# A change to a kernel

A Trainium2 kernel in raw Bass. Each change is traced through the code before it is run; then its result is given, and at the end why.

## The inputs

From the reference program:

~~~python
kernel_name = 'mk_hybrid_d1_jaxref_r8_8d0e67'
~~~

The reference program's inputs, by name, type and shape:

~~~text
L0_attn_a_x: float32 [1, 2048, 256]
L0_attn_a_Wq: float32 [256, 256]
L0_attn_a_Wk: float32 [64, 256]
L0_attn_a_Wv: float32 [64, 256]
L0_attn_a_Wo: float32 [256, 256]
L0_attn_a_bo: float32 [256]
L0_attn_a_q_norm_w: float32 [16]
L0_attn_a_k_norm_w: float32 [16]
L0_attn_b_Wa: float32 [256, 256]
L0_attn_b_Wx: float32 [256, 256]
L0_attn_b_ba: float32 [256]
L0_attn_b_bx: float32 [256]
L0_attn_b_Lam: float32 [256]
L0_ffn_gate_weight: float32 [64, 256]
L0_ffn_Wg: float32 [64, 176, 256]
L0_ffn_Wu: float32 [64, 176, 256]
L0_ffn_Wd: float32 [64, 256, 176]
L0_ffn_Sg: float32 [352, 256]
L0_ffn_Su: float32 [352, 256]
L0_ffn_Sd: float32 [256, 352]
~~~

## The kernel

This version passes the check below. Parts that the changes do not touch are left out, as marked.

~~~python
from contextlib import ExitStack
import numpy as np
import concourse.bass as bass
from concourse import mybir
F32 = mybir.dt.float32
BF16 = mybir.dt.bfloat16
U32 = mybir.dt.uint32
I32 = mybir.dt.int32
ALU = mybir.AluOpType
ACT = mybir.ActivationFunctionType
AX = mybir.AxisListType
P = 128
T, C = 2048, 256
NT = T // P
CT = 4
NC = NT // CT
# ... lines 17 to 23 left out
E, M, CAP, TOPK, NGRP, TOPG = 64, 176, 96, 6, 8, 3
# ... lines 25 to 29 left out
EU = 8
SPARE, SPARE2 = 10, 4
EX = SPARE + SPARE2
RING = EX + EU
WF = CH * 2 * M + 2 * C
EH = 4
NH = E // EH
# ... lines 37 to 42 stand in the diff
QR = 24
BIG, YBIG = 8192.0, 16384.0
GATES = (0, 2, 1, 3)
ZW = 688
VW = 32
LN_EPS, RMS_EPS = 1e-5, 1e-6
ALL, FIRST, LAST = (0, CT), (0, CT // 2), (CT // 2, CT)
def constants():
    p = np.arange(P)
    ident = np.eye(P)
    before = (p[:, None] < p[None, :]) * 1.0
    neg = np.where(p[:, None] > p[None, :], -1e30, 0.0)
    wide = np.zeros((P, 2 * P))
    wide[:, P] = 1.0
    tail = np.where(p[:, None] > np.arange(NT)[None, :], np.exp(-SOFT_CAP), 0.0)
# ... lines 58 to 66 stand in the diff
    for name, a in zip(("ident", "before", "neg", "wide", "tail", "base", "lastv", "ycode", "ybase", "tok"), parts):
        where[name] = (at, at + a.shape[1])
        at += a.shape[1]
    inv = 1.0 / 10000.0 ** (np.arange(0, D, 2, dtype=np.float32) / np.float32(D))
    freqs = np.outer(np.arange(T, dtype=np.float32), inv.astype(np.float32))
    cs = np.stack([np.cos(freqs), np.sin(freqs)], 1).astype(np.float32)
    cs = cs.reshape(NT, P, 2, D // 2).transpose(1, 2, 0, 3)
    return np.concatenate(parts, 1).astype(np.float32), where, np.ascontiguousarray(cs)
def chunks_in(buffer, chunks):
    return len(range(buffer, chunks, NXP))
def hybrid_kernel(nc, x_d, wqkv_d, wo_d, bo_d, nw_d, gate_d, wgu_d, wd_d, sgu_d, sd_d, wab_d, bab_d,
                  const_d, cs_d, out_d, where):
    with ExitStack() as whole:
        def sem(name):
            return whole.enter_context(nc.semaphore(name))
        def keep(name, shape, dt=F32):
            return whole.enter_context(nc.sbuf_tensor(name, shape, dt))
        buf_d = [nc.dram_tensor(f"expert_in{f}", [E * CAP, RW], F32).ap() for f in range(2)]
        y_d = [nc.dram_tensor(f"expert_out{f}", [YROWS, C], F32).ap() for f in range(2)]
        buf_e = [b.rearrange("(e s) c -> s e c", s=CAP) for b in buf_d]
        xn_d = nc.dram_tensor("normed", [T, C], F32).ap()
        PS = whole.enter_context(nc.psum_tensor("PS", [P, 8, 512], F32))
        X = keep("X", [P, NT, C])
# ... lines 90 to 101 left out
        WovT = keep("WovT", [E, T])
# ... lines 103 to 122 left out
        shared_space = keep("shared_space", [P, NT * QK * D])
        qk = shared_space[:].rearrange("p (t h d) -> p t h d", t=NT, h=QK)
# ... lines 125 to 129 left out
        def const(name):
            return consts[:, where[name][0]:where[name][1]]
        x_loaded = [sem(f"x_loaded{c}") for c in range(NC)]
        c_loaded, w_loaded, r_loaded, bo_loaded, wo_loaded, presets, zero_ready = map(
            sem, ("c_loaded", "w_loaded", "r_loaded", "bo_loaded", "wo_loaded", "presets", "zero_ready"))
        xna_ready, xnaT_psum, xnaT_ready, qkv_psum, qkv_copied, ones_ready, sums_psum, vrep_ready = map(
            sem, ("xna_ready", "xnaT_psum", "xnaT_ready", "qkv_psum", "qkv_copied", "ones_ready", "sums_psum", "vrep_ready"))
        early_exps, early_sel, early_tw, early_tanh = map(sem, ("early_exps", "early_sel", "early_tw", "early_tanh"))
        bab_loaded, wab_loaded = map(sem, ("bab_loaded", "wab_loaded"))
        tails_psum, tails_ready, parts_ready, spare_psum, spare_taken = map(
            sem, ("tails_psum", "tails_ready", "parts_ready", "spare_psum", "spare_taken"))
        scores_ready, tanh_done, exp_done, probs_used, av_copied = map(
            sem, ("scores_ready", "tanh_done", "exp_done", "probs_used", "av_copied"))
        cleared, weights2_loaded, out_stored, paused = map(sem, ("cleared", "weights2_loaded", "out_stored", "paused"))
        rows_ready, rowsT_psum, rowsT_ready, logits_psum, shifted_ready, exps_ready = map(
            sem, ("rows_ready", "rowsT_psum", "rowsT_ready", "logits_psum", "shifted_ready", "exps_ready"))
        sel_ready, place_psum, placed, routed, tw_ready, tw_psum, last_taken, wov_copied = map(
            sem, ("sel_ready", "place_psum", "placed", "routed", "tw_ready", "tw_psum", "last_taken", "wov_copied"))
        shared_psum, shared_tanh, shared_act, shared_out, shared_added = map(
            sem, ("shared_psum", "shared_tanh", "shared_act", "shared_out", "shared_added"))
        dispatched = [sem(f"dispatched{i}") for i in range(NXP)]
        stored = [sem(f"stored{i}") for i in range(NXP)]
        last_index, last_rows, last_stored = map(sem, ("last_index", "last_rows", "last_stored"))
        ring_ld = [sem(f"ring_loaded{x}") for x in range(RING)]
        x_ld = [sem(f"expert_inputs{i}") for i in range(2)]
# ... lines 155 to 160 stand in the diff
        o95_loaded, ov_psum, ov_added, results_free, combined, stats_ready = map(
            sem, ("o95_loaded", "ov_psum", "ov_added", "results_free", "combined", "stats_ready"))
        normals_ready = sem("normals_ready")
        row_tile, recur_tile, half_rows, half_routed = map(sem, ("row_tile", "recur_tile", "half_rows", "half_routed"))
        xr_ready, xrT_psum, xrT_ready, gates_psum, gates_tanh, decay_ready = map(
            sem, ("xr_ready", "xrT_psum", "xrT_ready", "gates_psum", "gates_tanh", "decay_ready"))
        root_ready, input_ready, state_ready, state_psum, x3_ready, lam_abs, lam_exp = map(
            sem, ("root_ready", "input_ready", "state_ready", "state_psum", "x3_ready", "lam_abs", "lam_exp"))
        def bcast(ap, axis, shape):
            return ap.unsqueeze(axis).to_broadcast(shape)
        def row_statistics(dve, c, tiles=ALL):
            lo, hi = tiles
            for r in range(lo, hi):
                dve.bn_stats(st[:, r, :], X[:, c * CT + r, :])
# ... lines 175 to 193 left out
        def normed(dve, c, r, dst):
            return dve.tensor_scalar(dst, X[:, c * CT + r, :], mv[:, r, 0:1], rstd[:, r:r + 1], ALU.subtract, ALU.mult)
        def shifted(dve, lg, tiles=ALL):
            lo, hi = tiles
            dve.tensor_reduce(red[:, lo:hi], lg, AX.X, ALU.max)
            dve.drain()
            return dve.tensor_tensor(ex[:, lo:hi, :], lg, bcast(red[:, lo:hi], 2, [P, hi - lo, E]), ALU.subtract)
        def best_experts(dve, tiles=ALL):
            lo, hi = tiles
            dve.tensor_reduce(gs[:, lo:hi, 0:NGRP], ex[:, lo:hi, :].rearrange("p r (g e) -> p r g e", g=NGRP), AX.X, ALU.max)
            dve.tensor_reduce(rsum[:, lo:hi], ex[:, lo:hi, :], AX.X, ALU.add)
# ... lines 205 to 243 left out
        def slot_values(dve, k, tiles=ALL):
# ... lines 245 to 247 left out
            dve.scalar_tensor_tensor(nv, sl, CAP - 1.5, selb[:, lo:hi, :], ALU.is_lt, ALU.mult)
            dve.tensor_tensor(vl, bcast(const("base"), 1, [P, hi - lo, E]), sl, ALU.subtract)
# ... lines 250 to 252 left out
            dve.tensor_copy(xp[b][:, lo:hi, VCOL], const("ycode")[:, CT * c + lo:CT * c + hi])
        def overflow(dve, tiles=ALL):
            lo, hi = tiles
            dve.tensor_tensor(tw[:, lo:hi, E:2 * E], selb[:, lo:hi, :], nov[:, lo:hi, :], ALU.subtract)
# ... lines 257 to 263 left out
        def overflow_weights(dve, k, tiles=ALL):
# ... lines 265 to 267 left out
            dve.tensor_tensor(over, over, bcast(const("tok")[:, CT * c + lo:CT * c + hi], 2, [P, hi - lo, E]), ALU.mult)
            return dve.tensor_tensor(tw[:, lo:hi, 0:E], wsel[:, lo:hi, :], xp[b][:, lo:hi, C:C + E], ALU.subtract)
        def tile_counts(pe, bank, tiles=ALL):
            lo, hi = tiles
            for r in range(lo, hi):
                for j in range(lo, r + 1):
                    pe.matmul(PS[:, bank, r * E:(r + 1) * E], onesb[:] if j < r else tri[:], selb[:, j, :],
                              start=(j == lo), stop=(j == r), skip_group_check=True)
            for j in range(lo, hi):
                last = pe.matmul(PS[:, bank, CT * E:(CT + 1) * E], onesb[:], selb[:, j, :], start=(j == lo), stop=(j == hi - 1),
                                 skip_group_check=True)
            return last
        def dispatch_rows(pool, k, paced=None, pause=None, last_slot=None, tiles=ALL):
# ... lines 281 to 286 left out
            for r in range(*tiles):
                if last_slot and r == CT - 1:
                    last_slot(f)
                for j in range(TOPK):
                    if paced:
                        pool.wait_ge(exp_done, paced[0] + ((r - tiles[0]) * TOPK + j) // paced[1])
                    pool.indirect_dma_start(
                        out=buf_d[f], out_offset=bass.IndirectOffsetOnAxis(ap=didx[b][:, r, j:j + 1], axis=0),
                        in_=xp[b][:, r, :], in_offset=None, bounds_check=E * CAP - 1, oob_is_err=False)\
                        .then_inc(dispatched[b], 16)
                    if pause is not None:
# ... lines 298 to 301 left out
        def store_normed(sp, k):
            sp.wait_ge(rows_ready, k + 1)
            sp.dma_start(xn_d.rearrange("(i p) c -> p i c", p=P)[:, (k % NC) * CT:(k % NC + 1) * CT, :],
                         xp[k % NXP][:, :, 0:C]).then_inc(stored[k % NXP], 16)
        with ExitStack() as ctx:
# ... lines 307 to 312 left out
            sha = sb("sha", [P, NT])
            nw = sb("nw", [P, 2, D])
            cs = sb("cs", [P, 2, NT, D // 2])
            rot = sb("rot", [P, 2, 2, NT, D])
            negm = sb("negm", [P, P], BF16)
            sta_ = sb("sta_", [P, NT, 6])
            mva = sb("mva", [P, NT, 2])
            vea = sb("vea", [P, NT])
            rsa = sb("rsa", [P, NT])
            nta = sb("nta", [P, NT])
# ... lines 323 to 329 left out
            KT = sb("KT", [NPART * D, G, T], BF16)
            V = sb("V", [P, G, NT, VW])
            tails = sb("tails", [P, G, NT])
# ... lines 333 to 343 left out
            UNITS = [(CT * c, CT) for c in range(NC - 1)] + [(CT * K0 + r0, r1 - r0) for r0, r1 in (FIRST, LAST)]
            NU = len(UNITS)
            STEPS = [t0 + n if n == CT else (t0 + n) // 2 for t0, n in UNITS]
            def first_step(u, g):
                return G * sum(STEPS[:u]) + g * STEPS[u] if u < NU else G * sum(STEPS)
# ... lines 349 to 356 left out
            route_at = (dict(rows=11, logits=14, exps=18, shared=(18, 34, 40), place=24, over=42, down=43),
# ... lines 358 to 367 left out
            def _(sp):
                xt = x_d.rearrange("(i p) c -> p i c", p=P)
                sp.dma_start(X[:, 0:CT, :], xt[:, 0:CT, :]).then_inc(x_loaded[0], 16)
                sp.dma_start(consts[:], const_d).then_inc(c_loaded, 16)
                sp.dma_start(wqkv[:], wqkv_d).then_inc(w_loaded, 16)
                for c in range(1, NC):
                    sp.dma_start(X[:, CT * c:CT * (c + 1), :], xt[:, CT * c:CT * (c + 1), :]).then_inc(x_loaded[c], 16)
                sp.dma_start(cs[:], cs_d).then_inc(r_loaded, 16)
                sp.dma_start(nw[:], nw_d).then_inc(r_loaded, 16)
                sp.dma_start(bo[:], bo_d).then_inc(bo_loaded, 16)
                sp.dma_start(wo[:], wo_d).then_inc(wo_loaded, 16)
                for dst, src in ((wgate, gate_d), (sgu, sgu_d), (sd, sd_d)):
                    sp.dma_start(dst[:], src).then_inc(weights2_loaded, 16)
                sp.wait_ge(zero_ready, 1)
                sp.wait_ge(x_loaded[NC - 1], 16)
                for f in range(2):
                    for table, width in ((buf_d[f], 2 * RW), (y_d[f], ZW)):
                        flat = table.rearrange("r c -> (r c)").rearrange("(p n z) -> p n z", p=P, z=width)
                        sp.dma_start(flat, zero[:, 0:width].unsqueeze(1).to_broadcast([P, flat.shape[1], width])).then_inc(cleared, 16)
                for k in range(K0):
                    store_normed(sp, k)
                sp.wait_ge(cleared, 64)
# ... lines 390 to 401 left out
            def _(pe):
# ... lines 403 to 427 left out
                pe.wait_ge(qkv_copied, NT)
# ... lines 429 to 733 left out
            def _(dve):
# ... lines 735 to 897 left out
                def take_over(k):
                    bank = spare_bank()
                    dve.tensor_copy(WovT[:, CW * k:CW * (k + 1)], PS[0:E, bank, :])
                    dve.tensor_reduce(runlast[:, 1:2], PS[E:2 * E, bank, :], AX.X, ALU.max).then_inc(spare_taken, 1)
# ... lines 902 to 904 left out
                def shared_add(k):
                    for i in range(2):
                        bank = spare_bank()
                        xc = X[:, CT * k + 2 * i:CT * k + 2 * i + 2, :].rearrange("p r n -> p (r n)")
                        dve.tensor_tensor(xc, xc, PS[:, bank, :], ALU.add).then_inc(spare_taken, 1)
# ... lines 910 to 913 left out
                for b in range(NXP):
                    dve.memset(xp[b][:, :, VCOL + 1:RW], 0.0)
# ... lines 916 to 918 left out
                dve.tensor_copy(identb[:], const("ident"))
                dve.tensor_copy(negm[:], const("neg"))
                dve.tensor_copy(tri[:], const("before"))
                statistics(CT, NT)
                normalize(1)
                dve.scalar_tensor_tensor(sha[:, CT:NT], mva[:, CT:NT, 0], -1.0, rsa[:, CT:NT], ALU.mult, ALU.mult).then_inc(normals_ready, 1)
                dve.wait_ge(r_loaded, 32)
                for q in range(2):
                    for half_, (kind, sign) in ((0, (0, 1.0)), (1, (0, 1.0)), (0, (1, 1.0)), (1, (1, -1.0))):
                        src = half_ if kind == 0 else 1 - half_
                        dve.scalar_tensor_tensor(rot[:, q, kind, :, half_ * hd:(half_ + 1) * hd], cs[:, kind, :, :], sign,
                                                 nw[:, q, src * hd:(src + 1) * hd].unsqueeze(1).to_broadcast([P, NT, hd]),
# ... lines 931 to 934 left out
                for group in (0, 1):
                    for a in FIRST_HEADS[group]:
# ... lines 937 to 942 left out
                def take_tails():
                    bank = spare_bank()
                    dve.tensor_copy(tails[:], PS[:, bank, 0:G * NT].rearrange("p (g n) -> p g n", g=G)).then_inc(spare_taken, 1)
# ... lines 946 to 1067 left out
        WGU = keep("WGU", [P, EU, CH, 2 * M])
        WD_space = keep("WD_space", [P, EU * 2 * C])
        WD = WD_space[0:MH, :].rearrange("p (e m c) -> p e m c", e=EU, m=2)
        XE = keep("XE", [CAP, 2, EH, RW])
        XT = keep("XT", [P, 2, EH, CH, CAP])
        gth = keep("gth", [MH, 2, 2 * CAP])
        gta = keep("gta", [MH, 2 * CAP])
        ha = keep("ha", [MH, 2, 2, CAP])
        ob = keep("ob", [CAP, EU, C])
        wslot = keep("wslot", [CAP, 4, EH])
        yidx = keep("yidx", [CAP, 4, EH], U32)
# ... lines 1079 to 1085 stand in the diff
            if x >= EX:
                return WGU[:, x - EX, :, :], WD[:, x - EX, :, :]
            space, at = (spare_space, x * WF) if x < SPARE else (shared_space, (x - SPARE) * WF)
            return (space[:, at:at + CH * 2 * M].rearrange("p (h m) -> p h m", h=CH),
                    space[0:MH, at + CH * 2 * M:at + WF].rearrange("p (m c) -> p m c", m=2))
        def expert_weights(f, e):
            x = e % RING
            wgu, wd = ring_place(x)
            loads = f * len(range(x, E, RING)) + e // RING + 1
            return wgu, wd, ring_ld[x], 32 * loads
        def last_user(x):
# ... lines 1097 to 1106 stand in the diff
        ve3, rs3, nt3, sh3 = (keep(n, [P, 3 * CT]) for n in ("ve3", "rs3", "nt3", "sh3"))
        def before_at(c):
            return 2 * CT * (c % 2)
        AFTER_AT = CT
        lam = keep("lam", [P, 8, CH])
# ... lines 1112 to 1114 left out
        LATE_ORDER = ((0, CT), (2 * CT, 3 * CT), (CT, 2 * CT), (3 * CT, 3 * CT + 2), (3 * CT + 2, NT))
# ... lines 1116 to 1123 left out
        def _(sp):
            sp.dma_start(bab[:], bab_d).then_inc(bab_loaded, 16)
            def weights(f, e):
                wgu, wd, loaded, _ = expert_weights(f, e)
                if e >= RING:
                    sp.wait_ge(down_psum, f * E + e - RING + 1)
                elif f:
                    sp.wait_ge(down_psum, last_user(e % RING) + 1)
                sp.dma_start(wgu, wgu_d[e]).then_inc(loaded, 16)
                sp.dma_start(wd, wd_d[e]).then_inc(loaded, 16)
            def first_spare(f):
                if f:
                    sp.wait_ge(x3_ready, NC)
                    sp.wait_ge(results_free, NC)
                for e in range(SPARE):
                    weights(f, e)
            def first_spare2(f):
                sp.wait_ge(tw_psum, NC * (f + 1) - K0)
                sp.wait_ge(shared_act, (NC * (f + 1) - K0) * SC)
                for e in range(SPARE, EX):
                    weights(f, e)
# ... lines 1145 to 1154 stand in the diff
                if f and c == 0:
                    sp.wait_ge(results_free, NC)
# ... lines 1157 to 1163 stand in the diff
            first_spare(0)
# ... lines 1165 to 1170 stand in the diff
                weights(1, e)
            results(0, 3)
            for c in range(NC - 1):
                store_normed(sp, NC + c)
            first_spare(1)
# ... lines 1176 to 1181 stand in the diff
                sp.wait_ge(combined, n + 1)
                sp.dma_start(x_rows[:, lo:hi, :], X[:, lo:hi, :]).then_inc(out_stored, 16)
            sp.wait_ge(out_stored, 16 * len(LATE_ORDER))
        @block.gpsimd
        def _(pool):
            pool.memset(lrow[:, C:C + E], 1.0)
            pool.memset(lrow[:, VCOL:RW], 0.0)
            pool.drain()
            pool.tensor_copy(lrow[:, VCOL:VCOL + 1], const("lastv")[0:E, :])
            pool.drain()
            def last_slot(f):
# ... lines 1193 to 1197 left out
                pool.indirect_dma_start(out=lrow[:, 0:C], out_offset=None, in_=xn_d,
                                        in_offset=bass.IndirectOffsetOnAxis(ap=lidx[:], axis=0),
                                        bounds_check=T - 1, oob_is_err=False).then_inc(last_rows, 16)
            def send(f, e):
                i = f * E + e
                n, j = i // EH, i % EH
# ... lines 1204 to 1211 stand in the diff
                    compute_op=ALU.add)\
                    .then_inc(y_sent[i % EU], 16)
            def experts(f):
                for e in range(E):
                    send(f, e)
# ... lines 1217 to 1222 left out
        def _(pe):
            def turn_rows(k):
# ... lines 1225 to 1229 left out
                for r in range(*routed_tiles(k)):
# ... lines 1231 to 1236 left out
                    for h in range(CH):
                        at = (r // 2) * C + h * P
                        last = pe.transpose(PS[:, T0 + r % 2, at:at + P], xp[k % NXP][:, r, h * P:(h + 1) * P], const("ident"))
# ... lines 1240 to 1265 left out
            def shared_down(k):
                pe.wait_ge(shared_act, (k - K0 + 1) * SC)
                for r in range(CT):
                    for m in range(SC):
                        w = SMS[m][1] - SMS[m][0]
                        last = pe.matmul(PS[:, S0 + r // 2, (r % 2) * C:(r % 2 + 1) * C], sact[0:w, m, r * P:(r + 1) * P],
                                         sd[0:w, m, :], start=(m == 0), stop=(m == SC - 1), skip_group_check=True)
# ... lines 1273 to 1279 left out
            def turn_over(k):
                pe.wait_ge(tw_ready, k - K0 + 1)
                pe.wait_ge(shifted_ready, k - K0 + 1)
                for r in range(CT):
                    last = pe.transpose(PS[:, LG, r * P:(r + 1) * P], tw[:, r, :], const("ident"))
                last.then_inc(tw_psum, 1)
            def experts(f):
# ... lines 1287 to 1292 left out
                def turn(h):
# ... lines 1294 to 1297 left out
                    for j in range(EH):
                        for hh in range(CH):
                            last = pe.transpose(PS[:, 2 * (h % 2) + j // 2, ((j % 2) * CH + hh) * CAP:((j % 2) * CH + hh + 1) * CAP],
                                                XE[:, h % 2, j, hh * P:(hh + 1) * P], const("ident")[0:CAP, 0:CAP])
                    last.then_inc(xt_psum, 1)
                def gate_up(e):
                    i, h = f * E + e, e // EH
# ... lines 1305 to 1309 left out
                    for j in range(4):
                        for hh in range(CH):
                            last = pe.matmul(PS[0:MH, 4 + e % 2, j * CAP:(j + 1) * CAP], wgu[:, hh, MH * j:MH * (j + 1)],
                                             XT[:, h % 2, e % EH, hh, :], start=(hh == 0), stop=(hh == CH - 1))
                    last.then_inc(gu_psum, 1)
                def down(e):
# ... lines 1316 to 1320 left out
                    for m in range(2):
                        last = pe.matmul(PS[0:CAP, 6 + e % 2, 0:C], ha[:, e % 2, m, :], wd[:, m, :],
                                         start=(m == 0), stop=(m == 1))
                    last.then_inc(down_psum, 1)
                turn(0)
                for e in range(E):
                    gate_up(e)
                    if e % EH == 1 and e // EH + 1 < NH:
                        turn(e // EH + 1)
# ... lines 1330 to 1332 left out
            def overflow_rows(c):
# ... lines 1334 to 1338 left out
                for r in range(CT):
                    last = pe.matmul(PS[:, S0 + r // 2, (r % 2) * C:(r % 2 + 1) * C], WovT[:, (CT * c + r) * P:(CT * c + r + 1) * P], O95[:],
                                     start=True, stop=True, skip_group_check=True)
# ... lines 1342 to 1344 left out
            def dropped_late(lo, hi, stop):
                for i in range(lo, hi):
                    last = pe.matmul(late_bank(i), WovT[:, i * P:(i + 1) * P], O95[:], start=True, stop=stop, skip_group_check=True)
                return last
            def combine_late():
# ... lines 1350 to 1352 left out
                for n in LATE_DVE:
                    dropped_late(*LATE_ORDER[n], True).then_inc(late_psum, 1)
                for n in LATE_PE:
                    lo, hi = LATE_ORDER[n]
                    for i in range(lo, hi):
# ... lines 1358 to 1366 stand in the diff
                    pe.wait_ge(shared_act, (NC + c - 2 - K0) * SC + 1)
                elif c == 0:
                    pe.wait_ge(xt_ready, NH)
                for r in range(CT):
# ... lines 1371 to 1376 left out
                    for h in range(CH):
                        at = (r // 2) * C + h * P
                        last = pe.transpose(PS[:, T0 + r % 2, at:at + P], xr[:, r, h * P:(h + 1) * P], const("ident"))
# ... lines 1380 to 1395 left out
            def turn_state(c):
                pe.wait_ge(state_ready, c + 1)
                pe.wait_ge(gates_tanh, 4 * c + 4)
                for r in range(CT):
                    for h in range(CH):
                        last = pe.transpose(PS[:, A0 + r // 2, (r % 2) * C + h * P:(r % 2) * C + (h + 1) * P],
                                            qa_[:, h, r * P:(r + 1) * P], const("ident"))
# ... lines 1403 to 1443 left out
        def _(act):
# ... lines 1445 to 1470 left out
            def experts(f):
                def turned(h):
                    n = f * NH + h
                    act.wait_ge(xt_psum, n + 1)
                    for i in range(2):
                        last = act.activation(XT[:, h % 2, 2 * i:2 * i + 2, :, :].rearrange("p a h s -> p (a h s)"),
                                              PS[:, 2 * (h % 2) + i, 0:4 * CAP], ACT.Copy)
                    last.then_inc(xt_ready, 1)
                def gate(e):
# ... lines 1480 to 1483 left out
                    act.activation(gth[:, e % 2, :], PS[0:MH, 4 + e % 2, 0:2 * CAP], ACT.Tanh, scale=0.5).then_inc(gate_tanh, 1)
                def out(e):
                    i = f * E + e
                    n, j = i // EH, i % EH
                    if j == 0:
                        act.wait_ge(meta_ready, n + 1)
                    if i >= EU:
                        act.wait_ge(y_sent[i % EU], 16 * (i // EU))
                    act.wait_ge(down_psum, i + 1)
                    act.activation(ob[:, i % EU, :], PS[0:CAP, 6 + e % 2, 0:C], ACT.Copy,
                                   scale=wslot[:, n % 4, j:j + 1]).then_inc(out_copied, 1)
                def inputs(h):
# ... lines 1496 to 1499 left out
                    act.dma_start(XE[:, h % 2, :, :], buf_e[f][:, EH * h:EH * (h + 1), :]).then_inc(x_ld[h % 2], 16)
                act.wait_ge(last_rows, 16 * (f + 1))
                act.dma_start(buf_d[f].rearrange("(e s) c -> e s c", s=CAP)[:, CAP - 1, :], lrow[:]).then_inc(last_stored, 16)
# ... lines 1503 to 1508 left out
                for e in range(E):
                    gate(e)
                    if e % EH == 1 and e // EH + 1 < NH:
                        turned(e // EH + 1)
                    if e == 0:
                        inputs(2)
                    if e % EH == 3 and e // EH + 3 < NH:
                        inputs(e // EH + 3)
# ... lines 1517 to 1519 left out
            def scale_rows(k):
# ... lines 1521 to 1526 left out
                for r in range(CT):
                    i = AFTER_AT + r
                    act.activation(xp[b][:, r, 0:C], X[:, CT * c + r, :], ACT.Identity, scale=rs3[:, i:i + 1], bias=sh3[:, i:i + 1])\
                       .then_inc(row_tile if r < CT - 1 else rows_ready, 1)
            def scale_recur(c):
# ... lines 1532 to 1534 left out
                for r in range(CT):
                    i = before_at(c) + r
                    act.activation(xr[:, r, :], X[:, CT * c + r, :], ACT.Identity, scale=rs3[:, i:i + 1], bias=sh3[:, i:i + 1])\
# ... lines 1538 to 1601 left out
        def _(dve):
# ... lines 1603 to 1654 left out
            def shared_add(k):
                c = k % NC
                dve.wait_ge(shared_out, k - K0 + 1)
                xc = X[:, CT * c:CT * (c + 1), :].rearrange("p r n -> p (r n)")
                dve.tensor_tensor(xc, xc, PS[:, S0:S0 + 2, :].rearrange("p b n -> p (b n)"), ALU.add).then_inc(shared_added, 1)
# ... lines 1660 to 1688 left out
            def last_tokens(k):
                dve.wait_ge(tw_psum, k - K0 + 1)
                dve.tensor_reduce(runlast[:, 1:2], PS[E:2 * E, LG, :], AX.X, ALU.max).then_inc(last_taken, 1)
# ... lines 1692 to 1696 left out
            def slot_meta(f, h):
                n = f * NH + h
                s = n % 4
                dve.wait_ge(x_ld[h % 2], 16 * (n // 2 + 1))
                if n >= 4:
                    for j in range(EH):
                        i = (n - 4) * EH + j
# ... lines 1704 to 1711 stand in the diff
                for e in range(E):
                    i = f * E + e
                    if e % EH == 2 and e // EH + 1 < NH:
                        slot_meta(f, e // EH + 1)
                    dve.wait_ge(gate_tanh, i + 1)
                    if i >= 2:
                        dve.wait_ge(down_psum, i - 1)
                    bank = PS[0:MH, 4 + e % 2, :]
                    dve.scalar_tensor_tensor(gta[:], gth[:, e % 2, :], 1.0, bank[:, 0:2 * CAP], ALU.add, ALU.mult)
                    dve.drain()
# ... lines 1722 to 1727 stand in the diff
                xc = X[:, lo:hi, :].rearrange("p r n -> p (r n)")
                sums = PS[:, lo // 2:hi // 2, :].rearrange("p b n -> p (b n)")
                if n in LATE_PE:
                    dve.wait_ge(rows_summed, LATE_PE.index(n) + 1)
                else:
# ... lines 1733 to 1742 stand in the diff
                    dve.wait_ge(late_psum, LATE_DVE.index(n) + 1)
                dve.tensor_tensor(xc, xc, sums, ALU.add).then_inc(combined, 1)
            def statistics(before, after):
                parts = []
                if before is not None:
# ... lines 1748 to 1750 left out
                if after is not None:
# ... lines 1752 to 1755 left out
                for c, at in parts:
                    for r in range(CT):
                        if (before, after) == (0, None):
# ... lines 1759 to 1761 left out
                            if r == 1:
                                dve.bn_stats(st3[:, at, :], X[:, 0, :])
                        dve.bn_stats(st3[:, at + r, :], X[:, CT * c + r, :])
# ... lines 1765 to 1768 left out
                dve.drain()
                inverse_roots(dve, mv3[:, lo:hi, :], ve3[:, lo:hi], rs3[:, lo:hi], nt3[:, lo:hi], sh3[:, lo:hi]).then_inc(stats_ready, 1)
            def add_first_tile(r):
                if r == 1:
                    dve.wait_ge(ov_psum, 1)
# ... lines 1774 to 1795 stand in the diff
            def add_overflow(c):
                dve.drain()
                dve.wait_ge(ov_psum, c + 1)
                xc = X[:, CT * c:CT * (c + 1), :].rearrange("p r n -> p (r n)")
                dve.tensor_tensor(xc, xc, PS[:, S0:S0 + 2, :].rearrange("p b n -> p (b n)"), ALU.add).then_inc(ov_added, 1)
# ... lines 1801 to 1814 left out
            def recur_add(c):
                dve.wait_ge(state_psum, c + 1)
                xc = X[:, CT * c:CT * (c + 1), :].rearrange("p r n -> p (r n)")
                dve.tensor_tensor(xc, xc, PS[:, A0:A0 + 2, :].rearrange("p b n -> p (b n)"), ALU.add).then_inc(x3_ready, 1)
# ... lines 1819 to 1828 left out
            shared(K0, 2)
            lambdas()
            shared_add(K0)
            experts(0)
            statistics(0, None)
# ... lines 1834 to 1840 stand in the diff
                    statistics(c + 1 if c + 1 < NC else None, c - 1)
                if c == 1:
                    add_results(3)
                if c >= 2:
                    shared(k - 1, 1)
                    shared(k - 1, 2)
                    last_tokens(k - 1)
                if c:
                    shift(k)
                    choose(k)
                if c:
                    slots(k)
# ... lines 1853 to 1858 stand in the diff
                    recur_states(c)
                if c:
                    shared(k, 0)
                if c >= 2:
                    shared_add(k - 1)
# ... lines 1864 to 1872 left out
def kernel(**inputs):
    import concourse.bacc as bacc
    from concourse.bass_utils import run_bass_kernel_spmd as launch
    def arr(name):
        return np.asarray(inputs["L0_" + name])
    def halves(w):
        return np.ascontiguousarray(w.T.reshape(CH, P, -1).transpose(1, 0, 2))
    table, where, cs = constants()
    Wg, Wu, Wd = arr("ffn_Wg"), arr("ffn_Wu"), arr("ffn_Wd")
    laid = [
        ("x", arr("attn_a_x")[0]),
        ("wqkv", halves(np.concatenate([arr("attn_a_Wq"), arr("attn_a_Wk"), arr("attn_a_Wv")], 0))),
        ("wo", halves(arr("attn_a_Wo"))),
        ("bo", np.broadcast_to(arr("attn_a_bo").reshape(1, C), (P, C))),
        ("nw", np.broadcast_to(np.stack([arr("attn_a_q_norm_w"), arr("attn_a_k_norm_w")]), (P, 2, D))),
        ("gate", halves(arr("ffn_gate_weight"))),
        ("wgu", np.concatenate([Wg, Wu], 1).transpose(0, 2, 1).reshape(E, CH, P, 2 * M).transpose(0, 2, 1, 3)),
        ("wd", Wd.transpose(0, 2, 1).reshape(E, 2, MH, C).transpose(0, 2, 1, 3)),
        ("sgu", halves(np.concatenate([arr("ffn_Sg"), arr("ffn_Su")], 0))),
        ("sd", np.pad(arr("ffn_Sd").T, ((0, SC * P - MS), (0, 0))).reshape(SC, P, C).transpose(1, 0, 2)),
        ("wab", halves(np.concatenate([arr("attn_b_Wa"), arr("attn_b_Wx")], 0))),
        ("bab", np.stack([arr("attn_b_ba"), arr("attn_b_bx"), arr("attn_b_Lam")]).reshape(3, CH, P).transpose(2, 0, 1)),
# ... lines 1895 to 1899 left out
    for name, a in laid:
        arrays[f"in_{name}"] = a = np.ascontiguousarray(a)
        args.append(nc.dram_tensor(f"in_{name}", a.shape, mybir.dt.from_np(a.dtype), kind="ExternalInput").ap())
    args.append(nc.dram_tensor("out", (T, C), F32, kind="ExternalOutput").ap())
    hybrid_kernel(nc, *args, where)
    r = launch(nc, [arrays], core_ids=[0])
    return r.results[0]["out"].reshape(1, T, C)
~~~

## The check

Each version is built for the chip and then run in the instruction-level simulator with its race detector on. The run must end, and the outputs must be finite and agree with the reference within bounds. A version can fail by a data race, a semaphore race, a deadlock, NaN or inf, wrong values, a read of memory that it has not written, or a refusal by the build. The simulator fills memory that was never written with NaN and refuses most reads of bytes that still belong to an earlier tile.

## Change 1, to the kernel above

~~~diff
--- before.py
+++ after.py
@@ -37,6 +37,12 @@
 RW = C + E + 4
 VCOL = C + E
 NACC = 4
+LATE = 2
+TABLE_GROUPS = (0, 12, 13)
+def table_of(e):
+    return e % 4 if e < 48 else (e - 48) % 3 if e < 52 else e % 2
+def last_in_table(e, j):
+    return max([i for i in range(e) if table_of(i) == j], default=None)
 YROWS = NACC * T + E
 NXP = 2
 K0 = NC - 1
@@ -58,9 +64,10 @@
     tail[NT:] = 0.0
     e = np.arange(E)[None, :]
     base = np.broadcast_to(BIG - CAP * e, (P, E))
-    lastv = YBIG - (NACC * T + p[:, None] - p[:, None] % NACC)
+    tables = np.array([table_of(i) for i in range(E)])
+    lastv = YBIG - (NACC * T + p[:, None] - np.resize(tables, P)[:, None])
     ycode = YBIG - NACC * (P * np.arange(NT)[None, :] + p[:, None])
-    ybase = np.broadcast_to(YBIG + np.arange(EH)[None, :] % NACC, (P, EH))
+    ybase = np.broadcast_to(YBIG + np.concatenate([tables[EH * h:EH * (h + 1)] for h in TABLE_GROUPS])[None, :], (P, EH * len(TABLE_GROUPS)))
     tok = P * np.arange(NT)[None, :] + p[:, None] + 1.0
     parts = [ident, before, neg, wide, tail, base, lastv, ycode, ybase, tok]
     at, where = 0, {}
@@ -155,6 +162,7 @@
         xt_psum, xt_ready, gu_psum, gate_tanh, act_ready, down_psum, out_copied, meta_ready = map(
             sem, ("xt_psum", "xt_ready", "gu_psum", "gate_tanh", "act_ready", "down_psum", "out_copied", "meta_ready"))
         y_sent = [sem(f"y_sent{i}") for i in range(EU)]
+        table_ld, tables_added = [sem(f"table_loaded{i}") for i in range(2)], sem("tables_added")
         y_ld = [sem(f"y_loaded{i}") for i in range(CT)]
         late_ld = [[sem(f"late_loaded{c}_{i}") for i in range(CT)] for c in range(NC)]
         late_psum, rows_summed = map(sem, ("late_psum", "rows_summed"))
@@ -1079,7 +1087,8 @@
         spare_space = keep("spare_space", [P, SPARE * WF])
         def place_at(i, n):
             return spare_space[:, i * CT * C:(i + n) * CT * C]
-        GB = place_at(0, NACC).rearrange("p (r n) -> p r n", r=CT)
+        TA, TB = (place_at(NACC * i, NACC).rearrange("p (i n) -> p i n", i=NT) for i in range(2))
+        GB = place_at(0, LATE).rearrange("p (r n) -> p r n", r=CT)
         xr = place_at(NACC, 1).rearrange("p (r c) -> p r c", r=CT)
         xrT, ra_, ia_, qa_ = (place_at(NACC + i, 1).rearrange("p (h n) -> p h n", h=CH) for i in range(1, 5))
         def ring_place(x):
@@ -1097,10 +1106,10 @@
             return x + RING * (len(range(x, E, RING)) - 1)
         pause = keep("pause", [P, 384])
         O95 = keep("O95", [E, C])
-        result_width = CT * NACC * C
+        result_width = CT * LATE * C
         late_results = [GB, WGU[:].rearrange("p e h m -> p (e h m)")[:, 0:result_width].rearrange("p (r n) -> p r n", r=CT),
                         WD_space[:, 0:result_width].rearrange("p (r n) -> p r n", r=CT),
-                        place_at(NACC, NACC).rearrange("p (r n) -> p r n", r=CT)]
+                        place_at(NACC, LATE).rearrange("p (r n) -> p r n", r=CT)]
         hc = keep("hc", [P, CH])
         st3 = keep("st3", [P, 3 * CT, 6])
         mv3 = keep("mv3", [P, 3 * CT, 2])
@@ -1145,10 +1154,17 @@
             def experts(f):
                 for e in range(E - RING):
                     weights(f, e + RING)
+            def retired_tables(f):
+                for j, space, user in ((3, TA, 47), (2, TB, 50)):
+                    last = f * E + last_in_table(E, j)
+                    sp.wait_ge(y_sent[last % EU], 16 * (last // EU + 1))
+                    sp.wait_ge(down_psum, f * E + user + 1)
+                    sp.dma_start(space, y_d[f][0:NACC * T, :].rearrange("(i p k) c -> p i k c", p=P, k=NACC)[:, :, j, :]).then_inc(table_ld[3 - j], 16)
             def results(f, c):
                 if c == 0:
                     for q in range(EU):
                         sp.wait_ge(y_sent[q], 16 * (E // EU) * (f + 1))
+                    sp.wait_ge(tables_added, 2 * NC * (f + 1))
                     sp.dma_start(O95[:], y_d[f][NACC * T:YROWS, :]).then_inc(o95_loaded, 16)
                 if f == 0 and c:
                     sp.wait_ge(results_free, c)
@@ -1157,7 +1173,8 @@
                 for r in range(CT):
                     i = CT * c + r
                     results_tile = late_results[c][:, r, :] if f else GB[:, r, :]
-                    sp.dma_start(results_tile, y_d[f][NACC * P * i:NACC * P * (i + 1), :].rearrange("(p k) c -> p (k c)", k=NACC))\
+                    sp.dma_start(results_tile.rearrange("p (k c) -> p k c", k=LATE),
+                                 y_d[f][NACC * P * i:NACC * P * (i + 1), :].rearrange("(p k) c -> p k c", k=NACC)[:, 0:LATE, :])\
                       .then_inc(late_ld[c][r] if f else y_ld[r], 16)
             for e in range(EX, RING):
                 weights(0, e)
@@ -1165,6 +1182,7 @@
             sp.dma_start(wab[:], wab_d).then_inc(wab_loaded, 16)
             first_spare2(0)
             experts(0)
+            retired_tables(0)
             for c in range(3):
                 results(0, c)
             for e in range(EX, RING):
@@ -1176,6 +1194,7 @@
             store_normed(sp, NC + K0)
             first_spare2(1)
             experts(1)
+            retired_tables(1)
             for c in range(NC):
                 results(1, c)
             for n, (lo, hi) in enumerate(LATE_ORDER):
@@ -1204,8 +1223,9 @@
                 if j == 0:
                     pool.wait_ge(meta_ready, n + 1)
                 pool.wait_ge(out_copied, i + 1)
-                if e >= NACC:
-                    pool.wait_ge(y_sent[(i - NACC) % EU], 16 * ((i - NACC) // EU + 1))
+                if last_in_table(e, table_of(e)) is not None:
+                    last = f * E + last_in_table(e, table_of(e))
+                    pool.wait_ge(y_sent[last % EU], 16 * (last // EU + 1))
                 pool.indirect_dma_start(
                     out=y_d[f], out_offset=bass.IndirectOffsetOnAxis(ap=yidx[:, n % 4, j:j + 1], axis=0),
                     in_=ob[:, i % EU, :], in_offset=None, bounds_check=YROWS - 1, oob_is_err=False,
@@ -1358,9 +1378,9 @@
                         c, r = i // CT, i % CT
                         dropped_late(i, i + 1, False)
                         pe.wait_ge(late_ld[c][r], 16)
-                        for j in range(NACC):
+                        for j in range(LATE):
                             last = pe.matmul(late_bank(i), const("ident"), late_results[c][:, r, j * C:(j + 1) * C], start=False,
-                                             stop=(j == NACC - 1), skip_group_check=True)
+                                             stop=(j == LATE - 1), skip_group_check=True)
                     last.then_inc(rows_summed, 1)
             def turn_recur(c):
                 if c >= 2:
@@ -1704,8 +1724,9 @@
                         dve.wait_ge(y_sent[i % EU], 16 * (i // EU + 1))
                 flat = XE[:, h % 2, :, :].rearrange("p j c -> p (j c)")
                 w0 = C + EH * h
+                group = sum(h >= h0 for h0 in TABLE_GROUPS) - 1
                 dve.tensor_copy(wslot[:, s, :], flat[:, w0:w0 + (EH - 1) * (RW + 1) + 1:RW + 1])
-                dve.tensor_tensor(yidx[:, s, :], const("ybase")[0:CAP, :], XE[:, h % 2, :, VCOL], ALU.subtract)\
+                dve.tensor_tensor(yidx[:, s, :], const("ybase")[0:CAP, EH * group:EH * (group + 1)], XE[:, h % 2, :, VCOL], ALU.subtract)\
                    .then_inc(meta_ready, 1)
             def experts(f):
                 slot_meta(f, 0)
@@ -1722,6 +1743,12 @@
                     dve.scalar_tensor_tensor(ha[:, e % 2, :, :].rearrange("p m s -> p (m s)"), bank[:, 2 * CAP:4 * CAP], 0.5,
                                              gta[:], ALU.mult, ALU.mult).then_inc(act_ready, 1)
                     dve.drain()
+                    for j, space, first in ((0, TA, 54), (1, TB, 59)):
+                        if first <= e < first + NC:
+                            c = e - first
+                            dve.wait_ge(table_ld[j], 16 * (f + 1))
+                            xc = X[:, CT * c:CT * (c + 1), :]
+                            dve.tensor_tensor(xc, xc, space[:, CT * c:CT * (c + 1), :], ALU.add).then_inc(tables_added, 1)
             def combine_late(n):
                 lo, hi = LATE_ORDER[n]
                 c, r0, r1 = lo // CT, lo % CT, lo % CT + hi - lo
@@ -1733,10 +1760,7 @@
                     rows = late_results[c]
                     for r in range(r0, r1):
                         dve.wait_ge(late_ld[c][r], 16)
-                        tables = rows[:, r, :].rearrange("p (j q n) -> p j q n", j=NACC // 2, q=2)
-                        dve.tensor_tensor(tables[:, :, 0, :], tables[:, :, 0, :], tables[:, :, 1, :], ALU.add)
-                    dve.drain()
-                    dve.tensor_tensor(rows[:, r0:r1, 0:C], rows[:, r0:r1, 0:C], rows[:, r0:r1, 2 * C:3 * C], ALU.add)
+                        dve.tensor_tensor(rows[:, r, 0:C], rows[:, r, 0:C], rows[:, r, C:2 * C], ALU.add)
                     dve.drain()
                     dve.tensor_tensor(X[:, lo:hi, :], X[:, lo:hi, :], rows[:, r0:r1, 0:C], ALU.add)
                     dve.drain()
@@ -1774,22 +1798,16 @@
                     xc = X[:, 0:CT, :].rearrange("p r n -> p (r n)")
                     dve.tensor_tensor(xc, xc, PS[:, S0:S0 + 2, :].rearrange("p b n -> p (b n)"), ALU.add).then_inc(ov_added, 1)
                 dve.wait_ge(y_ld[r], 16)
-                tables = GB[:, r, :].rearrange("p (j n) -> p j n", j=NACC)
-                dve.tensor_tensor(tables[:, 0:2, :], tables[:, 0:2, :], tables[:, 2:4, :], ALU.add)
-                dve.drain()
-                dve.tensor_tensor(tables[:, 0, :], tables[:, 0, :], tables[:, 1, :], ALU.add)
-                dve.drain()
-                added = dve.tensor_tensor(X[:, r, :], X[:, r, :], tables[:, 0, :], ALU.add)
+                dve.tensor_tensor(GB[:, r, 0:C], GB[:, r, 0:C], GB[:, r, C:2 * C], ALU.add)
+                dve.drain()
+                added = dve.tensor_tensor(X[:, r, :], X[:, r, :], GB[:, r, 0:C], ALU.add)
                 if r == CT - 1:
                     added.then_inc(results_free, 1)
                 dve.drain()
             def add_results(c):
                 for r in range(CT):
                     dve.wait_ge(y_ld[r], 16 * (c + 1))
-                    tables = GB[:, r, :].rearrange("p (j q n) -> p j q n", j=NACC // 2, q=2)
-                    dve.tensor_tensor(tables[:, :, 0, :], tables[:, :, 0, :], tables[:, :, 1, :], ALU.add)
-                dve.drain()
-                dve.tensor_tensor(GB[:, :, 0:C], GB[:, :, 0:C], GB[:, :, 2 * C:3 * C], ALU.add)
+                dve.tensor_tensor(GB[:, :, 0:C], GB[:, :, 0:C], GB[:, :, C:2 * C], ALU.add)
                 dve.drain()
                 xc = X[:, CT * c:CT * (c + 1), :]
                 dve.tensor_tensor(xc, xc, GB[:, :, 0:C], ALU.add).then_inc(results_free, 1)
@@ -1834,7 +1852,6 @@
             add_results(1)
             add_overflow(1)
             statistics(1, None)
-            add_results(2)
             for c in range(NC + 1):
                 k = NC + c - 1
                 if c:
@@ -1853,6 +1870,8 @@
                     destinations(k)
                 if c < NC:
                     recur_inputs(c)
+                if c == 0:
+                    add_results(2)
                 if c + 2 < NC:
                     add_overflow(c + 2)
                 if c < NC:
~~~

### Trace

1. Hunks in order.
 - New `LATE`, `TABLE_GROUPS`, `table_of`, `last_in_table`.
 - `lastv` and `ybase` are rebuilt; `ybase` is 12 wide.
 - New semaphores `table_ld[2]` and `tables_added`.
 - New views `TA`, `TB` of `spare_space`; `GB` and `late_results` are halved to two tables.
 - SP: `retired_tables(f)` after `experts(f)`, a `tables_added` wait in `results`, narrower result loads.
 - Pool: `send` waits on the previous sender of the same table.
 - PE: the late sum runs over `LATE`.
 - DVE: `slot_meta` picks a `ybase` group; `experts` adds `TA`/`TB` into `X` at e=54..57 and 59..62; result sums are shortened; `add_results(2)` moves into the loop at c=0.

2. Table numbers. For e<48 the table is e%4; 48..51 give 0,1,2,0; 52..63 give 0,1,0,1. Table 3 last occurs at 47 and table 2 at 50. The groups: h=0..11 uses columns 0..3 (0,1,2,3), h=12 uses 4..7 (0,1,2,0), h=13..15 uses 8..11 (0,1,0,1). `group = sum(h >= h0 ...) - 1` gives 0, 1, 2 for those ranges. The slice [96, 4] matches `yidx[:, s, :]`.

3. Are row indices still right? A token row gives YBIG + table - (YBIG - 4*token) = 4*token + table. The last slot gives YBIG + table - YBIG + 8192 + e - table = 8192 + e, since `np.resize(tables, P)[e]` is the same table. e=51: table 0 on both sides, row 8243. An empty slot gives at least 16384, beyond `YROWS - 1` = 8255, and is skipped as before. The declaration of `consts` is left out; the width reaches it through `where` and the table, and grows by 32 bytes per partition.

4. Is accumulation to one row still serialised? `send` waits for the full count of the last sender to the same table. e=4 waits for 0; e=48 (table 0) waits for 44; e=50 waits for 46; e=51 (table 0) waits for 48; e=52 waits for 51; e=53 (table 1) waits for 49; e=63 waits for 61. These are completion counts, which the Trainium skill asks for between accumulates on the same bytes. Can the count be met by another send? The sends of i and i+8 share a semaphore, but ACT's `out(i)` waits `y_sent[i % EU]` at 16*(i//EU) first, so only one is in flight per semaphore.

5. `retired_tables` reads. For j=3, last = 64f+47, `y_sent[7]` at 16*6 = 96 for f=0, and 224 for f=1. Table 3's earlier sends 43, 39, ... are chained by step 4. For j=2, last = 50, `y_sent[2]` at 112 for f=0. Sends from 51 on touch only tables 0 and 1, hence other rows than k=3 or k=2; rows 8192 up lie outside the slice. The read and those writes share no byte. Concurrent sends to different tables already wrote different rows of `y_d` in the base.

6. Shapes: `"(i p k) c -> p i k c"` with p=128, k=4 gives i=16; row = 512i + 4p + k = 4*(128i+p)+k, matching `ycode`. The slice is [128,16,256], equal to `TA`. Each DMA has 1 KiB runs, far from the descriptor limit.

7. Does `TA`/`TB` overwrite live weights? `TA` is floats 0..4095, `TB` 4096..8191. WF = 704+512 = 1216, so `TA` touches ring slots 0..3 (slot 3 is 3648..4863) and `TB` slots 3..6 (slot 6 is 7296..8511). With RING=22 the last users are 44..47 and 47..50. The waits are `down_psum` at 64f+48 and 64f+51, incremented on PE after the gate and down products of those experts. SP has by then issued all of `experts(f)`; e=44..50 were the last loads into slots 0..6. Closed.

8. Later users of the space. `GB` (0..2047) is loaded in `results(f, 0)` after `tables_added` reaches 8 or 16: two tables times four chunks per pass gives exactly those. `late_results[3]` at 4096..6143 comes after the same wait on SP. `xr` and its neighbours over `TB` are written after `stats_ready` from statistics that DVE runs after `experts(0)`, whose e=63 trip drains after the last add. `first_spare(1)` waits for `x3_ready` and `results_free`.

9. Can the DVE wait at e=54 hang? Before it, DVE has raised `act_ready` for 54. `table_ld[0]` needs send 47 and down 47, which need act results through 47 and `meta_ready` through n=12, issued at e=46. SP's weight loads up to 63 wait for `down_psum` 64f+42 at most, by e - RING + 1. At e=59 the need is send 50. `slot_meta(15)` runs at e=58 ahead of any of this. ACT's exact lag of `out` is left out; `ob` allows eight, and the gaps here are 7 and 9 experts. A lag of that size would be needed to close a cycle, and `PS[..., 6 + e % 2, ...]` has two banks, so out(47) cannot trail down(49).

10. Added DVE neighbours. The `X` add at 54+c and the one at 59+c for the same chunk have the drains of the experts between them. `shared_add(K0)` before `experts(0)` is likewise drained long before. The drain after `act_ready` stays above the add. Both operands start at partition 0, so quadrants agree. Nothing printed has another engine reading `X` in this window: ACT's `scale_rows` feeds the dispatch that the expert inputs come from.

11. Shortened sums. `add_first_tile`: GB add, drain, X add, drain. `add_results`: four waits, one [P,4,256] add, drain, X add with `results_free`. `combine_late`: per-row adds, drain, X add, drain. Each read after write has a drain. PE: j=0 with `stop=False`, j=1 with `stop=True`, after the start=True matmul of `dropped_late`. The total per token is tables 0+1 here plus 2+3 through `X`: complete, no table twice.

12. `add_results(2)` now runs after `recur_inputs(0)`. SP's `results(0, 2)` needs `results_free` 2, from the first tiles and `add_results(1)`; `results(0, 3)` needs 3, which the moved call raises. Does `recur_inputs(0)` depend on results(0,3) or what follows on SP? It uses `xr`, `wab`, loaded earlier, and gates from PE, so no printed wait does. Chunk 2's statistics run at c=1 (`statistics(c + 1, ...)`), after the moved add and `add_overflow(2)`, which opens with a drain. `add_results(3)` at c=1 still follows.

13. Forecast: a pass. The riskiest access is the early load over ring slots 0..6 while experts still run; `sp.wait_ge(down_psum, f * E + user + 1)` with users 47 and 50 closes it, and the `y_sent` wait closes the DRAM side. The remaining risk lies in left-out waits of PE and ACT.

Verdict before the run: it passes the check (chance of passing: 88 in 100).

### Result

The version passed the check. It also gave the right result on a Trainium2 chip.

## Why change 1 passed

A near version failed with a semaphore race:

~~~text
SemaphoreRace: DVE (I-12494) waits for semaphore $205 table_loaded >= 16, which can be met by SP (I-6391) (incremented it to 16) and also by SP (I-6394) (incremented it to 32): on hardware the wait may pass after either.
~~~

From that version to this one:

~~~diff
--- before.py
+++ after.py
@@ -163,5 +163,5 @@
             sem, ("xt_psum", "xt_ready", "gu_psum", "gate_tanh", "act_ready", "down_psum", "out_copied", "meta_ready"))
         y_sent = [sem(f"y_sent{i}") for i in range(EU)]
-        table_ld, tables_added = sem("table_loaded"), sem("tables_added")
+        table_ld, tables_added = [sem(f"table_loaded{i}") for i in range(2)], sem("tables_added")
         y_ld = [sem(f"y_loaded{i}") for i in range(CT)]
         late_ld = [[sem(f"late_loaded{c}_{i}") for i in range(CT)] for c in range(NC)]
@@ -1160,5 +1160,5 @@
                     sp.wait_ge(y_sent[last % EU], 16 * (last // EU + 1))
                     sp.wait_ge(down_psum, f * E + user + 1)
-                    sp.dma_start(space, y_d[f][0:NACC * T, :].rearrange("(i p k) c -> p i k c", p=P, k=NACC)[:, :, j, :]).then_inc(table_ld, 16)
+                    sp.dma_start(space, y_d[f][0:NACC * T, :].rearrange("(i p k) c -> p i k c", p=P, k=NACC)[:, :, j, :]).then_inc(table_ld[3 - j], 16)
             def results(f, c):
                 if c == 0:
@@ -1747,5 +1747,5 @@
                         if first <= e < first + NC:
                             c = e - first
-                            dve.wait_ge(table_ld, 32 * f + 16 * (j + 1))
+                            dve.wait_ge(table_ld[j], 16 * (f + 1))
                             xc = X[:, CT * c:CT * (c + 1), :]
                             dve.tensor_tensor(xc, xc, space[:, CT * c:CT * (c + 1), :], ALU.add).then_inc(tables_added, 1)
~~~

The easiest place to break is the hand-over of the two table loads to DVE. `retired_tables` issues the `TA` load, then the `TB` load after waits on `y_sent` and `down_psum` only; nothing makes SP wait for the `TA` load to land. Both can be in flight together. The line that keeps this right is `.then_inc(table_ld[3 - j], 16)`, met by `dve.wait_ge(table_ld[j], 16 * (f + 1))`: j=3 pairs with `TA` and index 0, j=2 with `TB` and index 1.

The near version used one `table_ld` with `32 * f + 16 * (j + 1)`. Its message names DVE I-12494 waiting for 16, which SP I-6391 (to 16) or SP I-6394 (to 32) can meet; these are the `TA` and `TB` loads of f=0, since only `retired_tables` increments `table_ld` and it issues j=3 first. The rule stands in the message and in the Trainium skill's page on DMA: increments of two DMAs in flight on one semaphore can mix, so 16 does not prove that the first landed.

Across passes each semaphore is still reused, at 16 and 32. `sp.wait_ge(tables_added, 2 * NC * (f + 1))` orders this: SP stops in `results(0, 0)` until 8 adds have followed the f=0 waits.

The trace in hindsight. The forecast was right. One clause of step 9 is too wide: `slot_meta(15)` at e=58 runs ahead of the `TB` waits from e=59, yet after the `TA` waits at e=54..57. Those need `meta_ready` only through n=12, so nothing turns on it. The trace checked addresses, ring slots, chains of `y_sent` and drains, and step 7 closes the overwrite of live weights with recounted numbers. It never asked why `table_ld` must be two semaphores: step 1 lists them and step 9 uses index 0 only for a deadlock question. So the risk that the near version met was left unexamined, and step 13 ranked another access first.

Step 8's claim that `xr` is written after `stats_ready`, step 9's bound that out(47) cannot trail down(49), and step 12's reading of `recur_inputs` rest on left-out lines. The passing run settles the deadlock doubts for this build, and the chip run gave the right result.

To carry over. When a change adds two DMA loads that one engine waits for separately, check whether the second is issued before the first is known to have landed; if so, give each its own semaphore, or hold back the second load until the first is known to have landed. Where a later pass reuses such a semaphore, find the wait that holds back the next load until the consumer has passed or the earlier load is known to have landed.
